# A change to a kernel

A Trainium2 kernel in raw Bass. Each change is traced through the code before it is run; then its result is given, and at the end why.

## The inputs

From the reference program:

~~~python
kernel_name = 'mk_flamingo_gated_d2_seqx_r4_c89df9'
~~~

The reference program's inputs, by name, type and shape:

~~~text
x: float32 [8, 112, 512]
ctx_512: float32 [8, 375, 128]
g_xattn: float32 [2]
g_ffn: float32 [2]
L0_xattn_Wq: float32 [2048, 512]
L0_xattn_w_kc_q: float32 [16, 128, 384]
L0_xattn_w_kc_kv: float32 [16, 128, 128]
L0_xattn_W_qr: float32 [16, 384, 64]
L0_xattn_W_kr: float32 [16, 128, 64]
L0_xattn_Wo: float32 [512, 2048]
L0_ffn_w1: float32 [2048, 512]
L0_ffn_b1: float32 [2048]
L0_ffn_w2: float32 [512, 2048]
L0_ffn_b2: float32 [512]
L1_xattn_Wq: float32 [2048, 512]
L1_xattn_w_kc_q: float32 [16, 128, 384]
L1_xattn_w_kc_kv: float32 [16, 128, 128]
L1_xattn_W_qr: float32 [16, 384, 64]
L1_xattn_W_kr: float32 [16, 128, 64]
L1_xattn_Wo: float32 [512, 2048]
L1_ffn_W0: float32 [2048, 512]
L1_ffn_bias0: float32 [2048]
L1_ffn_W1: float32 [512, 2048]
L1_ffn_bias1: float32 [512]
~~~

## The kernel

This version passes the check below. Parts that the changes do not touch are left out, as marked.

~~~python
from contextlib import ExitStack
import concourse.bass as bass
from concourse import mybir
ALU = mybir.AluOpType
ACT = mybir.ActivationFunctionType
AX_X = mybir.AxisListType.X
F32 = mybir.dt.float32
F16 = mybir.dt.float16
BF16 = mybir.dt.bfloat16
ds = bass.ds
P = 128
B, S, D = 8, 112, 512
L, DC = 375, 128
H, K, DCQ, R = 16, 128, 384, 64
F = 2048
T = B * S
NT = T // P
HALF = T // 2
LC, LP = 3, L // 3
LPAD = L + 1
DK = D // P
QK = DCQ // P
FK = F // P
PAIRS = H // 2
ABS_W = 512
N_ABS = 2 * D * F // (P * ABS_W)
WC = 4
W_SCALE = 64.0
M_SCALE = 1024.0
P_SCALE = 2.0 ** 14
KV_SCALE = 64.0
MAGIC = 1.5 * 2.0 ** 23
EPS = 1e-5
TURN, SCORES, EXPS, NORM = ("T",), ("X",), ("E",), ("N",)
def ropes(u, *blocks):
    return [("B", u, j) for j in blocks]
TENSOR = ([
    [TURN, SCORES, ("A", 2), ("S", 0), ("K", 2), *ropes(2, 0, 1)],
    [TURN, SCORES, ("A", 3), ("S", 1), ("K", 3), *ropes(2, 2)],
    [TURN, SCORES, *ropes(3, 0, 1), ("S", 2), ("K", 4), *ropes(3, 2)],
    [TURN, SCORES, ("S", 3), ("K", 5), ("C", 1), ("U", 0)],
    [TURN, SCORES, ("A", 0), ("G", 0), ("S", 4), ("K", 6), *ropes(0, 0, 1)],
    [TURN, SCORES, ("A", 1), ("S", 5), ("K", 7), ("R", 0), *ropes(0, 2)],
    [TURN, SCORES, *ropes(1, 0, 1), ("S", 6), ("K", 0), *ropes(1, 2)],
    [TURN, SCORES, ("S", 7), ("K", 1), ("C", 0), ("U", 1)],
], [
    [TURN, SCORES, ("S", 0), ("K", 2), ("Q", 1)],
    [TURN, SCORES, ("S", 1), ("K", 3), ("G", 0)],
    [TURN, SCORES, ("S", 2), ("K", 4), ("W", 0)],
    [TURN, SCORES, ("S", 3), ("K", 5), ("M", 0)],
    [TURN, SCORES, ("S", 4), ("K", 6), ("U", 0)],
    [TURN, SCORES, ("S", 5), ("K", 7), ("R", 0), ("Q", 0)],
    [TURN, SCORES, ("S", 6), ("K", 0), ("U", 1)],
    [TURN, SCORES, ("S", 7), ("K", 1)],
])
SCALAR = ([
    [TURN, EXPS, ("A", 2), ("S", 0), ("K", 2), ("V", 0)],
    [TURN, EXPS, ("A", 3), ("S", 1), ("K", 3), ("V", 1)],
    [TURN, ("S", 2), EXPS, ("K", 4), ("H", 0)],
    [TURN, ("S", 3), EXPS, ("K", 5), ("H", 1), ("C", 1), ("U", 0)],
    [TURN, EXPS, ("A", 0), ("S", 4), ("K", 6), ("V", 2)],
    [TURN, EXPS, ("A", 1), ("S", 5), ("K", 7), ("R", 0), ("V", 3)],
    [TURN, ("S", 6), EXPS, ("K", 0)],
    [TURN, ("S", 7), EXPS, ("K", 1), ("C", 0), ("U", 1)],
], [
    [TURN, ("S", 0), EXPS, ("K", 2), ("Q", 1)],
    [TURN, ("S", 1), EXPS, ("K", 3)],
    [TURN, ("S", 2), EXPS, ("K", 4)],
    [TURN, ("S", 3), EXPS, ("K", 5), ("M", 0)],
    [TURN, ("S", 4), EXPS, ("K", 6), ("U", 0)],
    [TURN, ("S", 5), EXPS, ("K", 7), ("R", 0), ("Q", 0)],
    [TURN, ("S", 6), EXPS, ("K", 0), ("U", 1)],
    [TURN, ("S", 7), EXPS, ("K", 1)],
])
VECTOR = ([
    [SCORES, TURN, NORM, ("A", 2), ("S", 0), *ropes(2, 0, 1)],
    [SCORES, TURN, NORM, ("A", 3), ("S", 1), *ropes(2, 2)],
    [SCORES, *ropes(3, 0, 1), TURN, ("S", 2), *ropes(3, 2), NORM],
    [SCORES, TURN, ("S", 3), NORM, ("L", 0), ("C", 1), ("U", 0)],
    [("L", 1), SCORES, TURN, NORM, ("A", 0), ("G", 0), ("S", 4), *ropes(0, 0, 1)],
    [SCORES, TURN, NORM, ("A", 1), ("S", 5), ("R", 0), *ropes(0, 2)],
    [SCORES, *ropes(1, 0, 1), TURN, ("S", 6), *ropes(1, 2), NORM],
    [SCORES, TURN, ("S", 7), NORM, ("C", 0), ("U", 1)],
], [
    [SCORES, TURN, ("S", 0), NORM, ("Q", 1)],
    [SCORES, TURN, ("S", 1), NORM, ("G", 0)],
    [SCORES, TURN, ("S", 2), NORM, ("W", 0)],
    [SCORES, TURN, ("S", 3), NORM, ("M", 0)],
    [SCORES, TURN, ("S", 4), NORM, ("U", 0)],
    [SCORES, TURN, ("S", 5), NORM, ("R", 0), ("Q", 0)],
    [SCORES, TURN, ("S", 6), NORM, ("U", 1)],
    [SCORES, TURN, ("S", 7), NORM],
])
GPSIMD = ([
    [NORM, ("K", 2), *ropes(2, 1)],
    [NORM, ("K", 3), *ropes(2, 2)],
    [*ropes(3, 1, 2), NORM, ("K", 4)],
    [NORM, ("K", 5)],
    [NORM, ("K", 6), *ropes(0, 1)],
    [NORM, ("K", 7), *ropes(0, 2)],
    [*ropes(1, 1, 2), NORM, ("K", 0)],
    [NORM, ("K", 1)],
], [
    [NORM, ("K", 2)], [NORM, ("K", 3)], [NORM, ("K", 4)], [NORM, ("K", 5)],
    [NORM, ("K", 6)], [NORM, ("K", 7)], [NORM, ("K", 0)], [NORM, ("K", 1)],
])
MARKS = ("X", "T", "E", "N", "H", "L", "V")
SPLIT_KINDS = ("A", "C", "U", "M", "Q", "R")
def flamingo(nc, x_d, out_d, w, tab):
    with ExitStack() as ctx:
# ... lines 111 to 117 left out
        xnT = sb("xnT", [P, 2, DK, T], F16)
# ... lines 119 to 130 left out
        rinv = sb("rinv", [P, 2, 2], F32)
        SCRATCH = 17152
        arena = sb("arena", [P, 22528], F32)
        scratch = sb("scratch", [P, SCRATCH], F32)
# ... lines 135 to 209 left out
        def load_pair(sp, layer, q, free=None):
            order = ("qr", "kcq", "wq") if layer == 1 or free is not None else ("wq", "kcq", "qr")
# ... lines 212 to 253 left out
        def norm_apply(dve, m, t, x):
# ... lines 255 to 257 left out
            nc.vector.tensor_scalar(xn_sb[:, t % 2, :], x[:, t, :], n_mv[:, t, 0:1],
                                    n_rstd[:, t:t + 1], ALU.subtract,
                                    ALU.mult).then_inc(m.normed, 1)
# ... lines 261 to 268 left out
        def norm_high(act, m, t, bank):
            act.wait_ge(m.turned, t + 1)
            nc.scalar.activation(xnT[:, 0, :, t * P:(t + 1) * P],
                                 ps[:, bank, :].rearrange("p (c n) -> p c n", c=DK),
                                 ACT.Copy).then_inc(m.high, 1)
        def norm_low(dve, m, t, bank):
            dve.wait_ge(m.high, t + 1)
            nc.vector.tensor_tensor(xnT[:, 1, :, t * P:(t + 1) * P],
                                    ps[:, bank, :].rearrange("p (c n) -> p c n", c=DK),
                                    xnT[:, 0, :, t * P:(t + 1) * P],
                                    ALU.subtract).then_inc(m.low, 1)
# ... lines 280 to 309 left out
        def start_gpsimd(pool):
# ... lines 311 to 327 left out
            for b in range(0, B, 2):
                nc.gpsimd.tensor_tensor(kvn[0:LP, b:b + 2], kvn[0:LP, b:b + 2],
                                        kvt[0:LP, b:b + 2], ALU.add).then_inc(kv_roped, 1)
# ... lines 331 to 350 left out
        def kv_turn(pe, b):
# ... lines 352 to 355 left out
            for c in range(LC):
                last = nc.tensor.transpose(ps[:, 6 + b % 2, c * LP:(c + 1) * LP],
                                           kvn[0:LP, b, c, :], ident[0:LP, 0:LP])
            last.then_inc(kv_turned, 1)
        def kv_halves(act, b):
            act.wait_ge(kv_turned, b + 1)
            nc.scalar.activation(kvT[:, 0, b * L:(b + 1) * L], ps[:, 6 + b % 2, 0:L],
                                 ACT.Copy).then_inc(kv_high, 1)
        def kvn_high(act, b):
            act.wait_ge(kv_roped, b // 2 + 1)
            nc.scalar.activation(kvn_hi[0:LP, b:b + 2], kvn[0:LP, b:b + 2], ACT.Copy,
                                 scale=KV_SCALE).then_inc(kvn_halved, 1)
        def kvn_low(dve, b):
            dve.wait_ge(kvn_halved, b // 2 + 1)
            nc.vector.scalar_tensor_tensor(
                kvn_lo[0:LP, b:b + 2].rearrange("p b c d -> p (b c d)"),
                kvn[0:LP, b:b + 2].rearrange("p b c d -> p (b c d)"), KV_SCALE,
                kvn_hi[0:LP, b:b + 2].rearrange("p b c d -> p (b c d)"),
                ALU.mult, ALU.subtract).then_inc(kvn_split, 1)
        def kv_lows(dve, b):
            dve.wait_ge(kv_high, b + 1)
            nc.vector.tensor_tensor(kvT[:, 1, b * L:(b + 1) * L], ps[:, 6 + b % 2, 0:L],
                                    kvT[:, 0, b * L:(b + 1) * L],
                                    ALU.subtract).then_inc(kv_low, 1)
        asum = stat[:, 216:248]
        w_absed = sem("ternary_weights_abs")
        abs_loaded = [sem(f"ternary_part_loaded{i}") for i in range(2)]
        def attention(layer):
            groups = [g for slot in TENSOR[layer] for g in slot if g[0] not in MARKS]
            order = [g for g in groups if g[0] not in ("S", "K")]
            NG = len(order)
            at = {g: i for i, g in enumerate(order)}
            bank_of = {g: 2 + i % 4 for i, g in enumerate(groups)}
            N_THIS = at["C" if layer == 0 else "Q", 1] + 1
            this = order[:N_THIS]
            last_u = max((("U", 0), ("U", 1)), key=lambda g: (g in this, at[g]))
            split_order = [g for g in order if g[0] in SPLIT_KINDS]
            NS = len(split_order)
            split_at = {g: i for i, g in enumerate(split_order)}
            tag = f"l{layer}"
            raw = raw_sems[layer]
# ... lines 397 to 400 left out
            group_out = sem(f"{tag}_group_out")
# ... lines 402 to 414 left out
            turn_high = sem(f"{tag}_transposed_high")
            turn_out = sem(f"{tag}_transposed_out")
# ... lines 417 to 421 left out
            def nth_group(q, g):
                return nth(q, NG, at[g]) + (NG if g in this else 0)
# ... lines 424 to 432 left out
            def runs(p, g):
                if g[0] == "S":
                    return is_batch(batch(p, g[1], 3)[0])
                return is_batch(pair_of(p, g))
            def pair_of(p, g):
                return p if g in this or (g[0] == "K" and g[1] >= 2) else p + 1
            def bank(p, g):
                return ps[:, bank_of[g], :]
            def sums_ps(s):
                return bank(0, ("S", s))[:, 0:2 * S].rearrange("p (h n) -> p h n", h=2)
            def wait_bank(eng, p, g):
                here = [x for x in groups if bank_of[x] == bank_of[g]]
                i = here.index(g) - 1
                while True:
                    it = p if i >= 0 else p - 1
                    if isinstance(it, int) and it < -1:
                        return
                    if runs(it, here[i]):
                        break
                    i -= 1
                last = here[i]
                if last[0] == "S":
                    pair, s = batch(it, last[1], 3)
                    eng.wait_ge(sum_out, nth(pair, B, s))
                elif last[0] == "K":
                    eng.wait_ge(k_out, nth(pair_of(it, last), B, last[1]))
                else:
                    eng.wait_ge(group_out, nth_group(pair_of(it, last), last))
            turn_ps = ps[:, 6:8, :].rearrange("p a b -> p (a b)")[:, 0:LC * 288]\
                .rearrange("p (c n) -> p c n", c=LC)
            scores_ps = ps[:, 0:2, :]
            c_scale = 1.0 if layer == 0 else 1.0 / M_SCALE
            def pieces(p, g):
                kind, n = g[0], g[1]
                src = bank(p, g)
                if kind == "A":
                    return src[:, 0:HALF], qhk_hi[:, n % 2, :], qhk_lo[:, n % 2, :], 1.0 / W_SCALE
                if kind in ("C", "Q"):
# ... lines 471 to 473 left out
                if kind == "R":
                    return src[:, 0:2 * R], wkr_hi, wkr_lo, W_SCALE
                return src, mq_hi, mq_lo, M_SCALE
            with nc.Block() as block:
                @block.sync
                def _(sp):
                    if layer == 0:
                        start_sync(sp)
                    with sp.Fori(1, PAIRS) as q:
                        def free(n):
                            if n == "qr":
                                sp.wait_ge(group_done, nth_group(q - 1, ("R", 0)))
                            elif n in ("kckv", "wo"):
                                sp.wait_ge(group_done, nth_group(q - 1, last_u))
                            elif layer == 0:
                                sp.wait_ge(split_lo, nth(q - 1, 2, 0 if n == "wq" else 1))
                            else:
                                sp.wait_ge(group_done,
                                           nth_group(q - 1, ("M" if n == "wq" else "W", 0)))
                        load_pair(sp, layer, q, free)
                @block.tensor
                def _(pe):
                    def scores(p, s):
                        pe.wait_ge(group_out, nth_group(p, ("C" if layer == 0 else "Q",
# ... lines 498 to 502 left out
                        for i, (a, b) in enumerate(((qr_hi, kr_hi), (qr_hi, kr_lo), (qr_lo, kr_hi))):
                            for hh in range(2):
                                rows = slice(hh * R, (hh + 1) * R)
                                last = nc.tensor.matmul(scores_ps[:, hh, 0:L], a[rows, s, :],
# ... lines 507 to 509 left out
                    def keys(p, g):
                        q, b = pair_of(p, g), g[1]
                        wait_bank(pe, p, g)
                        pe.wait_ge(group_out, nth_group(q, ("R", 0)))
# ... lines 514 to 520 left out
                    def turn(p, s):
                        pe.wait_ge(prob_done, nth(p, B, s))
                        pe.wait_ge(turn_out, nth(p, B, s))
                        for c in range(LC):
                            for hh in range(2):
                                last = nc.tensor.transpose(
                                    turn_ps[0:LP, c, hh * S:(hh + 1) * S],
                                    prob[0:S, s % 2, hh, c * LP:(c + 1) * LP], ident[0:S, 0:S])
                        last.then_inc(turn_done, 1)
                    def weigh(it, slot):
                        p, s = batch(it, slot, 3)
                        pe.wait_ge(turn_out, nth(p, B, s) + 1)
                        if layer == 0 and isinstance(p, int) and p == 0:
                            pe.wait_ge(kvn_split, s // 2 + 1)
                        wait_bank(pe, it, ("S", slot))
                        for c in range(LC):
                            cols = slice(c * 2 * S, (c + 1) * 2 * S)
                            for i, (kv, pr) in enumerate(((kvn_hi, probT_hi), (kvn_hi, probT_lo),
                                                          (kvn_lo, probT_hi))):
                                last = nc.tensor.matmul(bank(it, ("S", slot))[:, 0:2 * S],
                                                        kv[0:LP, s, c, :],
                                                        pr[0:LP, s % 2, cols],
                                                        start=(c == 0 and i == 0),
                                                        stop=(c == LC - 1 and i == 2))
                        last.then_inc(sum_done, 1)
                    def three(out, lhs, rhs, chunks):
                        n = 0
                        for c in range(chunks):
                            for i, j in ((0, 0), (0, 1), (1, 0)):
                                last = nc.tensor.matmul(out, lhs[i](c), rhs[j](c), start=(n == 0),
                                                        stop=(n == 3 * chunks - 1))
                                n += 1
                        return last
                    def group(p, g):
                        kind, n = g[0], g[1]
                        if kind == "S":
                            weigh(p, n)
                            return
                        if kind == "K":
                            keys(p, g)
                            return
                        q, hh = pair_of(p, g), n % 2
                        out = bank(p, g)
                        wait_bank(pe, p, g)
                        if layer == 0 and first(p) and g == ("A", 0):
                            pe.wait_ge(n0.low, (HALF + P - 1) // P)
                        if kind == "A":
                            pe.wait_ge(split_lo, nth(q, 2, 0))
                            cols = slice((n // 2) * HALF, (n // 2 + 1) * HALF)
                            last = three(out[:, 0:HALF],
                                         [lambda c, v=v: v[:, c, hh * K:(hh + 1) * K]
                                          for v in (wq_hi, wq_lo)],
                                         [lambda c, i=i: xnT[:, i, c, cols] for i in range(2)], DK)
                        if kind == "Q":
                            pe.wait_ge(group_out, nth_group(q, ("M", 0)))
                            cols = slice(n * HALF, (n + 1) * HALF)
                            last = three(out[:, 0:HALF],
                                         [lambda c, v=v: v[:, c * P:(c + 1) * P]
                                          for v in (mq_hi, mq_lo)],
                                         [lambda c, i=i: xnT[:, i, c, cols] for i in range(2)], DK)
                        if kind == "B":
                            pe.wait_ge(group_out, nth_group(q, ("A", n)))
                            pe.wait_ge(split_lo, nth(q, 2, 1))
                            j = g[2]
                            last = three(out[:, 0:HALF],
                                         [lambda c, v=v: v[:, hh, j * P:(j + 1) * P]
                                          for v in (kcq_hi, kcq_lo)],
                                         [lambda c, v=v: v[:, n % 2, :]
                                          for v in (qhk_hi, qhk_lo)], 1)
                        if kind == "C":
                            pe.wait_ge(rope_add, nth(q, 8, 4 * n + 3))
                            pe.wait_ge(group_out, nth_group(q, ("G", 0)))
                            for c in range(QK):
                                for h in range(2):
                                    cols = slice(h * R, (h + 1) * R)
                                    last = nc.tensor.matmul(out[cols, 0:HALF], wqr[:, c, cols],
                                                            roped[:, h, c, :],
                                                            start=(c == 0), stop=(c == QK - 1))
                        if kind == "G":
# ... lines 600 to 603 left out
                        if kind == "R":
# ... lines 605 to 607 left out
                        if kind == "U":
                            pe.wait_ge(raw["kckv"], nth(q, 1, 0) * 16)
                            pe.wait_ge(raw["wo"], nth(q, 1, 0) * 16)
                            last = nc.tensor.matmul(out, raw_kckv[:, hh, :], raw_wo[:, hh, :],
                                                    start=True, stop=True)
                        if kind == "W":
                            pe.wait_ge(raw["kcq"], nth(q, 1, 0) * 16)
                            pe.wait_ge(group_out, nth_group(q, ("G", 0)))
                            for h in range(2):
                                cols = slice(h * R, (h + 1) * R)
                                for c in range(QK):
                                    at_k = (h * QK + c) * K
                                    last = nc.tensor.matmul(out[:, cols],
# ... lines 621 to 623 left out
                        if kind == "M":
                            pe.wait_ge(raw["wq"], nth(q, 1, 0) * 16)
                            pe.wait_ge(group_out, nth_group(q, ("W", 0)))
# ... lines 627 to 634 left out
                    def iteration(p, slots=range(B)):
                        for s in slots:
                            for g in TENSOR[layer][s]:
# ... lines 638 to 640 left out
                                elif g[0] == "T":
                                    if is_batch(batch(p, s, 2)[0]):
                                        turn(*batch(p, s, 2))
                                elif g[0] not in MARKS and runs(p, g):
# ... lines 645 to 654 left out
                    pe.wait_ge(group_out, NG)
# ... lines 656 to 663 left out
                def _(act):
                    def exps(p, s):
                        act.wait_ge(max_done, nth(p, B, s))
                        act.wait_ge(turn_done, nth(p, B, s))
                        for hh in range(2):
                            last = nc.scalar.activation(
                                prob[0:S, s % 2, hh, :], scores_ps[0:S, hh, 0:L], ACT.Exp,
                                bias=mxn[0:S, s % 2, hh:hh + 1],
                                accum_out=rsum[0:S, s % 2, hh:hh + 1])
                        last.then_inc(exp_done, 1)
                    def turned_out(p, s):
                        act.wait_ge(turn_done, nth(p, B, s) + 2)
                        act.wait_ge(sum_done, nth(p, B, s))
                        nc.scalar.activation(
                            probT_hi[0:LP, s % 2, :].rearrange("p (c n) -> p c n", c=LC),
                            turn_ps[0:LP, :, 0:2 * S], ACT.Copy,
                            scale=P_SCALE).then_inc(turn_high, 1)
                    def sums_high(p, s, slot):
                        act.wait_ge(sum_done, nth(p, B, s) + 2)
                        nc.scalar.activation(ctx_hi[:, ds(2 * p, 2), s * S:(s + 1) * S],
                                             sums_ps(slot), ACT.Copy,
                                             scale=1.0 / (P_SCALE * KV_SCALE)).then_inc(sum_high, 1)
                    def keys_out(p, g):
                        q, b = pair_of(p, g), g[1]
                        act.wait_ge(k_done, nth(q, B, b))
                        if not (first(p) or (isinstance(q, int) and q == 0 and b < 2)):
                            act.wait_ge(k_ready, nth(q, B, b - 2))
                        nc.scalar.activation(kr[:, b % 2, 0:L], bank(p, g)[:, 0:L], ACT.Copy,
                                             scale=1.0 / W_SCALE).then_inc(k_out, 1)
                    def group_hi(p, g):
# ... lines 694 to 699 left out
                        q = pair_of(p, g)
                        act.wait_ge(group_done, nth_group(q, g))
                        if g[0] == "U":
                            nc.scalar.activation(u_hi[:, ds(2 * q + g[1], 1), :],
                                                 bank(p, g)[:, None, :], ACT.Copy,
                                                 scale=W_SCALE).then_inc(group_high, 1)
                        else:
                            src, hi, _, scale = pieces(p, g)
                            nc.scalar.activation(hi, src, ACT.Copy, scale=scale)\
                                .then_inc(group_high, 1)
                    def weights_high(q, n):
                        name = ("wq", "kcq")[n]
                        act.wait_ge(raw[name], nth(q, 1, 0) * 16)
                        if not (isinstance(q, int) and q == 0):
                            act.wait_ge(group_done, nth_group(q - 1, (("A", 3), ("B", 3, 2))[n]))
# ... lines 715 to 719 left out
                        nc.scalar.activation(dst, src, ACT.Copy,
                                             scale=W_SCALE).then_inc(split_hi, 1)
                    def iteration(p, slots=range(B)):
                        for s in slots:
                            for g in SCALAR[layer][s]:
# ... lines 725 to 736 left out
                                elif g[0] not in MARKS and runs(p, g):
# ... lines 738 to 767 left out
                    iteration(PAIRS - 1)
                    iteration(PAIRS, range(3))
                @block.vector
                def _(dve):
                    def maxima(p, s):
                        dve.wait_ge(scores_done, nth(p, B, s))
                        nc.vector.tensor_reduce(mxn[0:S, s % 2, :], scores_ps[0:S, :, 0:L],
                                                AX_X, ALU.max, negate=True).then_inc(max_done, 1)
                    def reciprocal(p, s):
                        dve.wait_ge(exp_done, nth(p, B, s) + 1)
                        nc.vector.reciprocal(rinv[0:S, s % 2, :],
                                             rsum[0:S, s % 2, :]).then_inc(recip_done, 1)
                    def sums_low(p, s, slot):
                        dve.wait_ge(sum_high, nth(p, B, s))
                        nc.vector.scalar_tensor_tensor(
                            ctx_lo[:, ds(2 * p, 2), s * S:(s + 1) * S], sums_ps(slot),
                            1.0 / (P_SCALE * KV_SCALE),
                            ctx_hi[:, ds(2 * p, 2), s * S:(s + 1) * S],
                            ALU.mult, ALU.subtract).then_inc(sum_out, 1)
                    def rope(p, q, g):
# ... lines 788 to 790 left out
                        for dst, t, rows, to in (
# ... lines 792 to 796 left out
                            last = nc.vector.tensor_tensor(
                                dst[to].rearrange("p (b n) -> p b n", b=B // 2), src[rows],
                                ropeq[rows, t:t + 1, :].to_broadcast([n_rows, B // 2, S]),
                                ALU.mult)
                        return last
                    def group_lo(p, g):
                        kind, n = g[0], g[1]
                        if kind == "S":
                            sums_low(*batch(p, n, 3), n)
                            return
                        if kind == "K":
                            return
                        q = pair_of(p, g)
                        if kind in SPLIT_KINDS:
                            dve.wait_ge(group_high, nth_split(q, g))
                            if kind == "U":
                                h = ds(2 * q + n, 1)
                                nc.vector.scalar_tensor_tensor(
                                    u_lo[:, h, :], bank(p, g)[:, None, :], W_SCALE, u_hi[:, h, :],
                                    ALU.mult, ALU.subtract).then_inc(group_out, 1)
                            else:
                                src, hi, lo, scale = pieces(p, g)
                                nc.vector.scalar_tensor_tensor(
                                    lo, src, scale, hi, ALU.mult,
                                    ALU.subtract).then_inc(group_out, 1)
                            return
                        dve.wait_ge(group_done, nth_group(q, g))
                        if kind == "G":
                            nc.vector.tensor_copy(wqr.rearrange("p c n -> p (c n)"),
                                                  bank(p, g)[:, 0:DCQ]).then_inc(group_out, 1)
                        if kind == "W":
                            nc.vector.tensor_copy(w_sb, bank(p, g)[:, 0:2 * R])\
                                .then_inc(group_out, 1)
                        if kind == "B":
                            if g[2] in (0, 2) and not (first(p) and n == 0):
                                dve.wait_ge(rope_add, nth(q, 8, 2 * (n - 1) + g[2] // 2))
                            rope(p, q, g).then_inc(group_out, 1)
                    def turned_low(p, s):
                        dve.wait_ge(turn_high, nth(p, B, s))
                        nc.vector.scalar_tensor_tensor(
                            probT_lo[0:LP, s % 2, :].rearrange("p (c n) -> p c n", c=LC),
                            turn_ps[0:LP, :, 0:2 * S], P_SCALE,
                            probT_hi[0:LP, s % 2, :].rearrange("p (c n) -> p c n", c=LC),
                            ALU.mult, ALU.subtract).then_inc(turn_out, 1)
                    def weights_low(q, n):
                        dve.wait_ge(split_hi, nth(q, 2, n))
                        hi, lo, src = ((wq_hi, wq_lo, raw_wq.rearrange("p (c n) -> p c n", c=DK)),
                                       (kcq_hi, kcq_lo, raw_kcq.rearrange(
                                           "p (h n) -> p h n", h=2)[:, :, 0:DCQ]))[n]
                        nc.vector.scalar_tensor_tensor(lo, src, W_SCALE, hi, ALU.mult,
                                                       ALU.subtract).then_inc(split_lo, 1)
                    def iteration(p, slots=range(B)):
                        for s in slots:
                            for g in VECTOR[layer][s]:
                                if g[0] == "X":
                                    if is_batch(p):
                                        maxima(p, s)
                                elif g[0] == "T":
                                    if is_batch(batch(p, s, 2)[0]):
                                        turned_low(*batch(p, s, 2))
                                    if layer == 0 and isinstance(p, int) and p == 0 and s < B // 2:
                                        kvn_low(dve, 2 * s)
                                elif g[0] == "N":
                                    if is_batch(p):
                                        reciprocal(p, s)
                                elif g[0] == "L":
                                    if is_batch(p + 1):
                                        weights_low(p + 1, g[1])
                                elif g[0] not in MARKS and runs(p, g):
                                    group_lo(p, g)
                            if layer == 0 and first(p):
                                for b in kv_behind.get(s, ()):
                                    kv_lows(dve, b)
                    if layer == 0:
                        start_vector(dve)
                    dve.sem_inc(turn_out, 1)
                    dve.sem_inc(group_out, N_THIS)
# ... lines 874 to 880 left out
                def _(pool):
                    def add(q, u, second):
                        pool.wait_ge(group_out, nth_group(q, ("B", u, 2 if second else 1)))
# ... lines 884 to 886 left out
                    def keys_split(q, b):
# ... lines 888 to 892 left out
                        nc.gpsimd.tensor_tensor(kr_lo[:, b % 2, 0:L], kr[:, b % 2, 0:L],
                                                kr_hi[:, b % 2, 0:L],
                                                ALU.subtract).then_inc(k_ready, 1)
                    def normalise(p, s):
                        pool.wait_ge(recip_done, nth(p, B, s))
                        pool.sem_inc(taken, 1)
# ... lines 899 to 905 stand in the diff
                            for g in GPSIMD[layer][s]:
                                if g[0] == "N":
                                    if is_batch(p):
                                        normalise(p, s)
                                elif g[0] == "B" and runs(p, g):
                                    add(pair_of(p, g), g[1], g[2] == 2)
                                elif g[0] == "K" and runs(p, g):
                                    keys_split(pair_of(p, g), g[1])
# ... lines 914 to 963 left out
        def out_projection(layer, x_from):
# ... lines 965 to 978 left out
            with nc.Block() as block:
# ... lines 980 to 1030 left out
                def _(dve):
# ... lines 1032 to 1036 left out
                    def add(t):
# ... lines 1038 to 1040 left out
                        nc.vector.scalar_tensor_tensor(x_sb[:, t, :], ps[:, t % 2, :],
                                                       gscaled[:, layer:layer + 1], x_sb[:, t, :],
                                                       ALU.mult, ALU.add).then_inc(added, 1)
# ... lines 1044 to 1053 left out
                    def ternary(n):
# ... lines 1055 to 1061 left out
                        nc.vector.scalar_tensor_tensor(wtern[g][:, c, :], wraw[:, n % 2, :],
                                                       nthr[:, g:g + 1], junk[:, 0, :], ALU.is_lt,
                                                       ALU.subtract).then_inc(wused, 1)
                    def low_half(c):
                        dve.wait_ge(high, c + 1)
                        nc.vector.scalar_tensor_tensor(wsplit_lo[:, c, :], wraw[:, c % 2, :],
                                                       W_SCALE, wsplit_hi[:, c, :], ALU.mult,
                                                       ALU.subtract).then_inc(wused, 1)
# ... lines 1070 to 1096 left out
                def _(act):
                    if layer == 1:
                        for c in range(WC):
                            act.wait_ge(wload[c % 2], 16 * (c // 2 + 1))
                            nc.scalar.activation(wsplit_hi[:, c, :], wraw[:, c % 2, :], ACT.Copy,
                                                 scale=W_SCALE).then_inc(high, 1)
                        for t in range(NT):
                            norm_high(act, m, t, 4 + t % 2)
        def ffn0():
# ... lines 1106 to 1141 left out
            with nc.Block() as block:
                @block.sync
                def _(sp):
                    sp.dma_start(b1, w["b1"].to_broadcast([P, F])).then_inc(s_b1, 16)
# ... lines 1146 to 1175 left out
                def _(dve):
# ... lines 1177 to 1190 left out
                    def mean(t):
                        s = sc[:, t, :]
                        dve.wait_ge(gelu_done, t + 1)
                        nc.vector.tensor_scalar(s[:, NMEAN:NMEAN + 1], s[:, SUM:SUM + 1], -1.0 / F,
                                                None, ALU.mult).then_inc(h_mean, 1)
                    def scale(t):
                        s = sc[:, t, :]
                        dve.wait_ge(squared, t + 1)
                        nc.vector.tensor_scalar(s[:, VEPS:VEPS + 1], s[:, SQUARES:SQUARES + 1],
                                                1.0 / F, EPS, ALU.mult, ALU.add).then_inc(h_var, 1)
# ... lines 1201 to 1207 left out
                        nc.vector.scalar_tensor_tensor(s[:, QSCALE:QSCALE + 1],
                                                       s[:, RECIP:RECIP + 1], 127.0,
                                                       s[:, RSTD:RSTD + 1], ALU.mult,
                                                       ALU.mult).then_inc(hscale, 1)
                        nc.vector.tensor_scalar(s[:, FACTOR:FACTOR + 1], s[:, MAXN:MAXN + 1],
                                                nws[:, 1:2], gates[:, 2:3], ALU.mult, ALU.mult)
                    def rounded(t):
# ... lines 1215 to 1217 left out
                        nc.vector.tensor_scalar(hq[:, t % 2, :], h_sb[:, t % 3, :], MAGIC, 127.0,
                                                ALU.subtract, ALU.min).then_inc(hq_done, 1)
                    def finish(t):
                        dve.wait_ge(down_done, t + 1)
                        dve.wait_ge(xb_done, t + 1)
                        nc.vector.scalar_tensor_tensor(x_sb[:, t, :], ps[:, 7, :],
                                                       sc[:, t, FACTOR:FACTOR + 1], x_sb[:, t, :],
                                                       ALU.mult, ALU.add).then_inc(xout, 1)
# ... lines 1226 to 1304 left out
                def _(act):
                    act.preload_act_table(ACT.Gelu)
                    def xqT_out(t):
                        act.wait_ge(xqT_ps, t + 1)
                        nc.scalar.activation(xqT[:, t % 2].rearrange("p c n -> p (c n)"),
                                             psb[:, 4 * 1024:4 * 1024 + D],
                                             ACT.Copy).then_inc(xqT_sb, 1)
                    xqT_out(0)
                    xqT_out(1)
                    for k in range(NT + 5):
# ... lines 1315 to 1332 left out
                        if 0 <= k - 2 < NT:
# ... lines 1334 to 1337 left out
                            nc.scalar.activation(hqT[:, t % 2].rearrange("p c n -> p (c n)"),
                                                 psb[:, 5 * 1024:5 * 1024 + F],
                                                 ACT.Copy).then_inc(hqT_sb, 1)
                        if 0 <= k - 5 < NT:
                            norm_high(act, m, k - 5, 4)
        def ffn1():
# ... lines 1344 to 1358 left out
            with nc.Block() as block:
# ... lines 1360 to 1371 left out
                def _(pe):
# ... lines 1373 to 1382 left out
                    def down(t, bank):
                        pe.wait_ge(rounded, t + 1)
                        for c in range(FK):
                            cols = slice((c % 4) * 512, (c % 4 + 1) * 512)
# ... lines 1387 to 1403 left out
                def _(act):
# ... lines 1405 to 1407 left out
                    def gelu(j, f, bank):
                        act.wait_ge(up_done, j * FK + f + 1)
                        nc.scalar.activation(dT[:, ds(f, 1), j * HALF:(j + 1) * HALF],
                                             ps[:, bank:bank + 1, 0:HALF], ACT.Gelu,
                                             bias=bias0[:, ds(f, 1)],
                                             scale=1.0 / W_SCALE).then_inc(gelu_done, 1)
                    with act.Fori(0, FK // 8) as g:
                        for i in range(8):
                            gelu(0, 8 * g + i, i % 4)
                            if i % 4 == 0:
                                act.wait_ge(w_loaded[i // 4], 16 * g + 16)
                                nc.scalar.activation(w1_hi[:, ds(2 * g + i // 4, 1), :],
                                                     wraw[:, i // 4:i // 4 + 1, :], ACT.Copy,
                                                     scale=W_SCALE).then_inc(high, 1)
# ... lines 1422 to 1425 left out
                def _(dve):
                    dve.sem_inc(rounded, 2)
                    for c in range(WC):
                        dve.wait_ge(high, c + 1)
                        nc.vector.scalar_tensor_tensor(w1_lo[:, c, :], wraw[:, c % 2, :], W_SCALE,
                                                       w1_hi[:, c, :], ALU.mult,
                                                       ALU.subtract).then_inc(w_used, 1)
# ... lines 1433 to 1450 left out
def kernel(**inputs):
# ... lines 1452 to 1459 left out
    order = np.concatenate([q[0:128], q[192:320], q[128:192], q[320:384]])
# ... lines 1461 to 1503 left out
        return nc.dram_tensor(name, a.shape, mybir.dt.from_np(a.dtype), kind="ExternalInput").ap()
# ... lines 1505 to 1513 left out
~~~

## The check

Each version is built for the chip and then run in the instruction-level simulator with its race detector on. The run must end, and the outputs must be finite and agree with the reference within bounds. A version can fail by a data race, a semaphore race, a deadlock, NaN or inf, wrong values, a read of memory that it has not written, or a refusal by the build. The simulator fills memory that was never written with NaN and refuses most reads of bytes that still belong to an earlier tile.

## Change 1, to the kernel above

~~~diff
--- before.py
+++ after.py
@@ -899,7 +899,7 @@
                         for hh in range(2):
                             last = nc.gpsimd.tensor_scalar(
                                 prob[0:S, s % 2, hh, :], prob[0:S, s % 2, hh, :],
-                                rinv[0:S, s % 2, hh:hh + 1], None, ALU.mult)
+                                rinv[0:S, s % 2, hh:hh + 1], P_SCALE, ALU.mult, ALU.mult)
                         last.then_inc(prob_done, 1)
                     def iteration(p, slots=range(B)):
                         for s in slots:
~~~

### Trace

1. The diff has one hunk, in GpSimd's `normalise(p, s)`. The `tensor_scalar` over `prob[0:S, s % 2, hh, :]` had the scalar `rinv[0:S, s % 2, hh:hh + 1]`, `None` and one op `ALU.mult`. It now has a second scalar `P_SCALE` (2.0 ** 14 = 16384) and a second `ALU.mult`. It touches `prob`, both halves hh = 0 and 1, in place. No semaphore, bank, shape or index changes.

2. Legality. Can GpSimd take a [P, 1] pointer scalar together with an immediate? The operands stay in SBUF, so GpSimd's lack of PSUM access is not involved. The Trainium skill (DVE scalar operands) ties dtypes only between two pointer scalars on the Vector engine, and an immediate there is fp32. `ffn0` already passes two scalars with two ops to `tensor_scalar`. Nothing printed points at a refusal.

3. Ordering. `pool.wait_ge(recip_done, nth(p, B, s))` stays in front, and `last.then_inc(prob_done, 1)` stays behind the hh = 1 instruction. The bytes read and written are those of before: 112 partitions, slot s % 2, both heads. TensorE's `turn` waits on `prob_done` as before. No access and no increment is added, so there is no new race and no new cycle of waits.

4. Values at `prob`. `exps` writes exp(score - max) in two activations per batch, with `accum_out=rsum[...]`. `reciprocal` gives 1/rsum. Before the change each row summed to 1 over L = 375 columns. After it each row sums to 16384, and its largest element lies between 16384/375 = 43.7 and 16384. If `prob` is fp32 or any 16-bit float, this is still finite.

5. Who reads `prob` next? `turn` transposes it into `turn_ps` against `ident`, so the values arrive unscaled. `turned_out` then writes `probT_hi` with `ACT.Copy, scale=P_SCALE`. Is that factor dropped anywhere to offset the new one? The diff has no second hunk, so it applies again: total 2^14 * 2^14 = 2^28 = 268435456.

6. Size of `probT_hi`. The largest element of each row is now between 268435456/375 = 715828 and 268435456. Formerly it lay between 43.7 and 16384. The allocation of `probT_hi` is in the lines left out. The printed code splits operands into a high and a low half, `xnT` is printed as `F16`, and 2^14 is a scale that keeps a probability of 1 under the fp16 maximum of 65504. With fp16, every softmax row has at least one element above the maximum, even a perfectly uniform row, since 715828 > 65504. It becomes +inf.

7. First trip: layer 0, p = 0, s = 0. `normalise(0, 0)` scales slot 0; two slots later `turned_out` writes `probT_hi[0:LP, 0, :]` with inf in it. `turned_low` computes `turn_ps * P_SCALE - probT_hi` = finite - inf = -inf into `probT_lo`. A middle batch (s = 4, slot 0) and the last (PAIRS - 1, s = 7, slot 1) take the same path.

8. Does it spread? `weigh` accumulates `kvn_hi` with `probT_hi`, `kvn_hi` with `probT_lo`, and `kvn_lo` with `probT_hi` in one group. For a nonzero kvn element the first two products are opposite infinities, whose sum is NaN. `sums_high` copies it to `ctx_hi`, and `sums_low` writes it to `ctx_lo`. In `out_projection`, `add` forms `ps * gscaled + x_sb`; a NaN survives any gate, zero included.

9. Could the later scale cancel the factor? `sums_high` and `sums_low` use `1.0 / (P_SCALE * KV_SCALE)`, which undoes one P_SCALE only. If `probT_hi` had a wide exponent range instead, the context would still be 16384 times too large: finite wrong values, or an overflow if `ctx_hi` is fp16. So no dtype choice rescues the result.

10. Weighing. The double scaling is certain on every schedule and in both layers. Races, hangs and build refusals find no support in steps 2 and 3. The first symptom expected is inf in `probT_hi`, then NaN in the sums and the output. Wrong finite values are the fallback only if the unprinted dtype is wider than fp16.

Verdict before the run: it produces NaN or inf (chance of passing: 2 in 100).

### Result

The version produced NaN or inf.

~~~text
NonfiniteError: scratch has 82307 nonfinite elements, 97.98452380952381%
~~~

## Trying a fix

Step 6 found this fault. The total of 84000 elements implied by 82307 at 97.98% equals LP * 2 * S * LC = 125 * 672, one `probT_hi` write, likely placed in `scratch`. `turned_out` and `turned_low` must both stop applying `P_SCALE`, since `normalise` now supplies it.

~~~diff
--- before.py
+++ after.py
@@ -678,5 +678,5 @@
                             probT_hi[0:LP, s % 2, :].rearrange("p (c n) -> p c n", c=LC),
                             turn_ps[0:LP, :, 0:2 * S], ACT.Copy,
-                            scale=P_SCALE).then_inc(turn_high, 1)
+                            scale=1.0).then_inc(turn_high, 1)
                     def sums_high(p, s, slot):
                         act.wait_ge(sum_done, nth(p, B, s) + 2)
@@ -836,5 +836,5 @@
                         nc.vector.scalar_tensor_tensor(
                             probT_lo[0:LP, s % 2, :].rearrange("p (c n) -> p c n", c=LC),
-                            turn_ps[0:LP, :, 0:2 * S], P_SCALE,
+                            turn_ps[0:LP, :, 0:2 * S], 1.0,
                             probT_hi[0:LP, s % 2, :].rearrange("p (c n) -> p c n", c=LC),
                             ALU.mult, ALU.subtract).then_inc(turn_out, 1)
~~~

`probT_hi` again receives at most about 16384, below the fp16 maximum, and `probT_lo` is the matching residual. The single `P_SCALE` is undone by `sums_high` and `sums_low`. A power of two adds no rounding of its own. Waits, banks and shapes stay as they were. The remaining risk is the unprinted dtype of `prob`; it is likely fp32, and even fp16 would hold 16384. A left-out second reader of `prob` is unlikely. Chance of passing: 96 in 100.

The patched version passed the check.

The run confirms that the patched version builds and passes the check; it was not run on a chip. The patch cures the fault: `P_SCALE` enters once, in `normalise`, and both halves drop it together. It keeps the whole change and adds no wait. The two hunks were only run together. That `probT_hi` lies in `scratch` and that nothing else reads `prob` are guesses at left-out lines, which the pass does not settle.

## Why change 1 failed

The deciding rule is the code's own arithmetic together with the fp16 range: a probability may carry `P_SCALE` once on its way to `probT_hi`, because 2^14 fits under 65504 and `1.0 / (P_SCALE * KV_SCALE)` undoes it once. Before the change `normalise` left each row summing to 1, which protected these lines. A chip would be harmed too (not run): even without overflow the code cancels only one factor, leaving results 16384 times too large.

The trace in hindsight. The verdict was right. Step 5 decided it by finding the second `scale=P_SCALE` still in `turned_out`, and step 6 turned it into overflow. Step 6 rested on an unprinted allocation for fp16; the nonfinite count supports its guess. It argued from each row's largest element, at least 715828, which is correct but modest: nearly the whole slot overflowed. Steps 7 and 8 follow the inf onward to `probT_lo`, the sums and the output, beyond where the run likely stopped. The doubt of step 2, a pointer scalar with an immediate on GpSimd, leaned on Vector-engine lines; the patched version keeps that instruction and passes, which settles it for the build and the simulator.

To carry over. When a scale factor is folded into an earlier instruction, follow the value through every later read (here both the high and the low half) and check that the old factor is gone or is undone further on, then compare the product with the range of the narrowest dtype on the way.
